# A change to a kernel

A Trainium2 kernel in Tile. Each change is traced through the code before it is run; then its result is given, and at the end why.

## The kernel

This version passes the check below. Parts that the changes do not touch are left out, as marked.

~~~python
from contextlib import ExitStack
import concourse.bass as bass
import concourse.tile as tile
from concourse import mybir
from concourse._compat import with_exitstack
F32 = mybir.dt.float32
I32 = mybir.dt.int32
AF = mybir.ActivationFunctionType
OP = mybir.AluOpType
AX = mybir.AxisListType
P = 128
D = 128
H = 2
C = D // H
MSG = 64
TD = 32
ED = TD + MSG
GT = 4
GE = GT * P
# ... lines 20 to 34 left out
T = 8
CE = T * P
NN = P // H
NQ = 4
GN = NN // NQ
GH = P // NQ
QE = CE // NQ
NC = 104
NG = NQ * NC
EW = ED + 1
BITS = 8
# ... lines 46 to 51 stand in the diff
ROOT = D ** -0.5
LN_EXP = 6
SQRT = 3
# ... lines 55 to 61 stand in the diff
    NB = -(-N // P)
    NP = NB * P
    NF = N // P
    NR = N - NF * P
    EP = next(p for p in range(P, 0, -1) if E % p == 0)
    EC = E // EP
    G = E // GE + NB
    const = ctx.enter_context(tc.tile_pool(name="const", bufs=1))
    dram = ctx.enter_context(tc.tile_pool(name="dram", bufs=1, space=bass.MemoryType.DRAM))
# ... lines 71 to 80 left out
    ident = const.tile([P, P], F32, name="ident")
    nc.vector.tensor_scalar(ident, jp, 0.0, None, op0=OP.is_equal)
    before = const.tile([P, P], F32, name="before")
    nc.vector.tensor_scalar(before, jp, 0.0, None, op0=OP.is_gt)
# ... lines 85 to 92 left out
        nc.sync.dma_start(t, bass.AP(tensor=ap.tensor, offset=ap.offset, ap=[[0, P], [1, n]]))
# ... lines 94 to 98 left out
    order = ctx.enter_context(ExitStack())
    op = order.enter_context(tc.tile_pool(name="order", bufs=1))
    dsti = op.tile([EP, EC], I32, name="dsti")
    nc.sync.dma_start(dsti, dst.rearrange("(p j) -> p j", j=EC))
    srci = op.tile([EP, EC], I32, name="srci")
# ... lines 104 to 110 stand in the diff
    nc.sync.dma_start(xall[:, :NF, :], x[:NF * P, :].rearrange("(b p) d -> p b d", p=P))
    nv = const.tile([P, NB], F32, name="nv")
    nc.vector.memset(nv, 0.0)
    nc.sync.dma_start(nv[:, :NF], node_vec[:NF * P].rearrange("(b p) -> p b", p=P))
    if NR:
        nc.sync.dma_start(nv[:NR, NF:NF + 1], node_vec[NF * P:N].rearrange("(p a) -> p a", a=1))
    wt = {}
    for c, w in ((1, conv1), (2, conv2)):
# ... lines 119 to 130 left out
        nc.vector.tensor_scalar(bqs, bq, 1.0 / C ** 0.5, None, op0=OP.mult)
        wt[c] = (wq, bqs, wkvs, bkvs, we)
    tw = bcast("tw", time_w, TD)
    tb = bcast("tb", time_b, TD)
    bng = column("bng", bn_g)
    bnb = column("bnb", bn_b)
# ... lines 137 to 143 stand in the diff
        nc.scalar.dma_start(flat[:, s:s + n], zeros[:, :n])
    hi_i = op.tile([EP, EC], I32, name="hi_i")
    nc.vector.tensor_scalar(hi_i, dsti, 7, None, op0=OP.arith_shift_right)
    lo_i = op.tile([EP, EC], I32, name="lo_i")
    nc.vector.tensor_scalar(lo_i, dsti, P - 1, None, op0=OP.bitwise_and)
    hi = op.tile([EP, EC], F32, name="hi")
    nc.vector.tensor_copy(hi, hi_i)
    lo1 = op.tile([EP, EC], F32, name="lo1")
    nc.vector.tensor_scalar(lo1, lo_i, 1.0, None, op0=OP.add)
    srcf = op.tile([EP, EC], F32, name="srcf")
    nc.vector.tensor_copy(srcf, srci)
    with tc.tile_pool(name="ow", bufs=2) as ow, tc.tile_pool(name="ops", bufs=1, space=bass.MemoryType.PSUM) as ops:
        per = op.tile([EP, NB], F32, name="per")
        for b in range(NB):
            oh = ow.tile([EP, EC], F32, name="oh")
# ... lines 159 to 181 left out
        rows = const.tile([P, G], I32, name="rows")
        nc.vector.tensor_scalar(rows, blk, float(P), row, op0=OP.mult, op1=OP.add)
# ... lines 184 to 186 left out
        fresh = const.tile([P, G], F32, name="fresh")
# ... lines 188 to 190 left out
        for b in range(NB):
            oh = ow.tile([EP, EC], F32, name="oh")
            nc.vector.tensor_scalar(oh, hi, float(b), None, op0=OP.is_equal)
            run = ow.tile([EP, EC], F32, name="run")
            nc.vector.tensor_tensor_scan(run, ones[:EP, 0:1].to_broadcast([EP, EC]), oh, off[:, b:b + 1],
                                         OP.mult, OP.add)
            hit = ow.tile([EP, EC], F32, name="hit")
            nc.vector.tensor_mul(hit, run, oh)
# ... lines 199 to 205 stand in the diff
        pq = psum.tile([P, GE], F32, name="pq", tag="pq")
        nc.tensor.matmul(pq[:, :n * P], wq, hT, start=True, stop=True)
        qs = work.tile([P, 4, P], F32, name="qs", tag="qs")
# ... lines 209 to 211 left out
        kv = work.tile([P, 4, w], F32, name=f"kv{c}", tag="kv")
# ... lines 213 to 220 left out
    with tc.tile_pool(name="pw", bufs=2) as pw, tc.tile_pool(name="pps", bufs=2, space=bass.MemoryType.PSUM) as pps:
        for b0 in range(0, NB, 4):
# ... lines 223 to 231 left out
    with tc.tile_pool(name="rw", bufs=3) as rwp:
# ... lines 233 to 246 left out
    srcs = const.tile([P, G, GT], I32, name="srcs")
    dloc = const.tile([P, G, GT], F32, name="dloc")
    def encode(r, kv, work):
        def t3(name):
            return work.tile([P, GT, TD], F32, name=name)
        shape = [P, GT, TD]
# ... lines 253 to 265 left out
        nc.vector.tensor_scalar(h, z, COS[-1], None, op0=OP.mult)
        for a in COS[-2:0:-1]:
            nc.vector.scalar_tensor_tensor(h, h, a, z, op0=OP.add, op1=OP.mult)
        nc.scalar.activation(r[:, :, :TD], h, AF.Copy, bias=COS[0])
    def conv(c, kv_d, qt_d, agg_d):
        we = wt[c][4]
# ... lines 272 to 278 stand in the diff
            p_pt = cs.enter_context(tc.tile_pool(name=f"p_pt{c}", bufs=2, space=bass.MemoryType.PSUM))
            p_av = cs.enter_context(tc.tile_pool(name=f"p_av{c}", bufs=1, space=bass.MemoryType.PSUM))
# ... lines 281 to 286 left out
            def front(g):
# ... lines 288 to 297 left out
                nc.gpsimd.indirect_dma_start(out=qt, out_offset=None, in_=qt_d,
                                             in_offset=bass.IndirectOffsetOnAxis(ap=rowsg, axis=0))
                kv = load.tile([P, GT, w], F32, name="kv")
                for t in range(GT):
                    nc.gpsimd.indirect_dma_start(out=kv[:, t, :], out_offset=None, in_=kv_d,
                                                 in_offset=bass.IndirectOffsetOnAxis(ap=srcs[:, g, t:t + 1], axis=0))
# ... lines 304 to 327 left out
            def back(g, qt, kve, kt, mask):
# ... lines 329 to 337 left out
                mp = work.tile([P, H], F32, name="mp")
# ... lines 339 to 345 left out
                keep = work.tile([P, H], F32, name="keep")
# ... lines 347 to 350 left out
                for h in range(H):
                    nc.scalar.activation(s[:, h, :], s[:, h, :], AF.Exp, bias=neg[:, h:h + 1],
                                         accum_out=sums[:, h:h + 1])
                    pp = p_pt.tile([P, GT, P], F32, name="pp")
# ... lines 355 to 375 left out
                nc.gpsimd.indirect_dma_start(out=agg_d, out_offset=bass.IndirectOffsetOnAxis(ap=rowsg, axis=0),
                                             in_=res, in_offset=None)
# ... lines 378 to 381 left out
    conv(1, kv1_d, qt1_d, agg1_d)
    with ExitStack() as bs:
# ... lines 384 to 390 stand in the diff
            nc.sync.dma_start(a[:, :n], agg1_d[b0 * P:(b0 + n) * P, :].rearrange("(b p) d -> p b d", p=P))
            nc.vector.tensor_add(a[:, :n], a[:, :n], skip[:, b0:b0 + n])
            pt = pps.tile([P, GE], F32, name="pt")
            for i in range(n):
                nc.tensor.transpose(pt[:, i * P:(i + 1) * P], a[:, i, :], ident)
            nc.scalar.copy(hT[:, b0 * P:(b0 + n) * P], pt[:, :n * P])
        mu = one.tile([P, 1], F32, name="mu")
        nc.vector.tensor_reduce(mu, hT[:, :N], AX.X, OP.add)
        nc.vector.tensor_scalar(mu, mu, 1.0 / N, None, op0=OP.mult)
        nc.vector.tensor_scalar(hT, hT, mu, None, op0=OP.subtract)
# ... lines 401 to 409 left out
        for b0 in range(0, NB, 4):
# ... lines 411 to 415 left out
    with tc.tile_pool(name="ln", bufs=2) as ln:
        nb = 7
        for b0 in range(0, NB, nb):
            n = min(nb, NB - b0)
            shape = [P, n, D]
# ... lines 421 to 443 left out
def load_features(nc, pl, x, node_vec):
    N = x.shape[0]
    NF = N // P
    NR = N - NF * P
    rows = pl.rows = pl.hT[:, :NF * (1 + D)].rearrange("p (b d) -> p b d", d=1 + D)
    pl.cuts = list(zip(range(0, NF, 12), [*range(12, NF, 12), NF]))
    nc.sync.dma_start(pl.times, node_vec[:NF * P].rearrange("(p b) -> p b", b=NF))
    for i, (b0, b1) in enumerate(pl.cuts):
        nc.sync.dma_start(rows[:, b0:b1, 1:], x[:NF * P, :].rearrange("(p b) d -> p b d", b=NF)[:, b0:b1])
        if i == 0:
            nc.sync.dma_start(pl.rest[:NR, 1:], x[NF * P:N, :])
            nc.sync.dma_start(pl.rest[:NR, 0:1], node_vec[NF * P:N].rearrange("(p a) -> p a", a=1))
def pass_features(nc, pl, dram, N):
    NF = pl.rows.shape[1]
    pl.xv_d = dram.tile([N, 1 + D], F32, name="xv_d")
    to = pl.xv_d[:NF * P, :].rearrange("(p b) d -> p b d", b=NF)
    for i, (b0, b1) in enumerate(pl.cuts):
# ... lines 461 to 465 left out
def room(nc, pl, const, c, w, brief=None):
    wq, wk = ((brief or const).tile([P, D], F32, name=f"{name}{c}") for name in ("fwq", "fwk"))
    web, ws = (const.tile([P, D], F32, name=f"{name}{c}") for name in ("fwe", "fws"))
    bq, bk = (const.tile([P, 1], F32, name=f"{name}{c}") for name in ("fbq", "fbk"))
    nc.gpsimd.memset(web[ED:], 0.0)
    pl.raw[c] = (wq, wk, web, bq, bk)
    pl.web[c] = web
    pl.ws[c] = ws
    return ((wq, w["Wq"]), (wk, w["Wk"]), (web[:ED], w["We"]), (bq, w["bq"].rearrange("(p a) -> p a", a=1)),
            (bk, w["bk"].rearrange("(p a) -> p a", a=1)), (web[ED:EW], w["bv"].rearrange("(a d) -> a d", a=1)),
            (ws, w["Ws"]))
def load_column(eng, const, name, ap):
    t = const.tile([P, 1], F32, name=name)
    eng.dma_start(t, ap.rearrange("(p a) -> p a", a=1))
    return t
def broadcast(nc, const, name, ap, n):
    t = const.tile([P, n], F32, name=name)
    nc.sync.dma_start(t, bass.AP(tensor=ap.tensor, offset=ap.offset, ap=[[0, P], [1, n]]))
    return t
def load_others(nc, pl, const, conv2, bn_g, bn_b):
    for i, (to, ap) in enumerate(pl.later):
# ... lines 487 to 489 left out
    pl.bs2 = broadcast(nc, const, "fbs2", conv2["bs"], D)
    yield
    pl.bng = load_column(nc.sync, const, "fbng", bn_g)
    pl.bnb = load_column(nc.sync, const, "fbnb", bn_b)
    yield
def matrices(nc, pl, c, const, bank, brief=None):
    wq, wk, web, bq, bk = pl.raw[c]
    turned = []
    for i, w in enumerate((wq, wk, web)):
        pt = bank()
        nc.tensor.transpose(pt, w, pl.ident)
        t = (brief or const).tile([P, P], F32, name=f"ftr{c}{i}")
        if i < 2:
            nc.scalar.copy(t, pt)
        else:
            nc.vector.memset(t, 0.0)
            nc.vector.tensor_copy(t[:, :ED], pt[:, :ED])
            nc.vector.tensor_copy(t[:, ED:EW], bk)
        turned.append(t)
        yield
    wqt, wkt, wett = turned
    for i, kt in enumerate((wkt, wett)):
        for h in range(H):
            r = slice(h * C, (h + 1) * C)
            pm = bank()
            nc.tensor.matmul(pm, wqt[r, :], kt[r, :], start=True, stop=True)
            a = const.tile([P, P], F32, name=f"fm{c}{h}{i}")
            nc.scalar.activation(a, pm, AF.Copy, scale=-1.0 / C ** 0.5)
            pb = bank()
            nc.tensor.matmul(pb[:, 0:1], kt[r, :], bq[r, :], start=True, stop=True)
            b = const.tile([P, 1], F32, name=f"fb{c}{h}{i}")
            nc.vector.tensor_scalar(b, pb[:, 0:1], -1.0 / C ** 0.5, None, op0=OP.mult)
            pl.mats[c].append((a, b))
            yield
    if c == 0:
        pl.mats[c].append((pl.ws[0], pl.bs1))
def codes(nc, pl, const, mw, bank):
    cn = mw.tile([P, P], F32, name="fcn")
    nc.vector.memset(cn, 0.0)
    bits = mw.tile([P, BITS], I32, name="fnbits")
    nc.vector.tensor_tensor(bits, pl.lanes.to_broadcast([P, BITS]), pl.bitm, OP.bitwise_and)
    nc.vector.tensor_scalar(cn[:, ED:ED + BITS], bits, 0.0, APART, op0=OP.not_equal, op1=OP.mult)
# ... lines 532 to 539 stand in the diff
        pg = bank()
        pl.step = nc.tensor.matmul(pg, a, fT, start=True, stop=True)
        if i == 2 * H:
            skip = work.tile([P, GE], F32, name="fskip", tag="fskip", bufs=1)
            nc.scalar.activation(skip, pg, AF.Identity, bias=b)
            nc.scalar.dma_start(pl.skip_d[:, b0 * GE:(b0 + 1) * GE], skip)
        elif i < H:
            nc.scalar.activation(o[:, :, i, 0], pg, AF.Identity, bias=b)
        else:
            nc.vector.scalar_tensor_tensor(
                o[:, :, i - H, 1].rearrange("p (b n) -> p b n", n=P), pg.rearrange("p (b n) -> p b n", n=P), b,
                pl.code[:, None, :].to_broadcast([P, GE // P, P]), op0=OP.add, op1=OP.add)
# ... lines 552 to 573 stand in the diff
    N = x.shape[0]
    E = dst.shape[0]
    NP = pl.NP
    hT = pl.hT
    ident, wv, web, tw, tb = pl.ident, pl.wv, pl.web, pl.tw, pl.tb
    const = ctx.enter_context(tc.tile_pool(name="fconst", bufs=1))
    dram = ctx.enter_context(tc.tile_pool(name="fdram", bufs=1, space=bass.MemoryType.DRAM))
    h_d = dram.tile([N + NN, D], F32, name="h_d")
    hn_d = dram.tile([N, D], F32, name="hn_d")
    at_round = [0]
    stats = const.tile([P, -(-N // GE), 6], F32, name="fstats")
# ... lines 585 to 591 stand in the diff
        if k == NC - 1:
            return range(2 * g - 3, 2 * g + 1)
        return range(max(2 * g - 1, 0 if k == 0 else -1), 2 * g + 2 + (k == g == 0))
    whole = (E - (NC - 1) * CE) // P
    qpi = const.tile([P, 1], F32, name="qpi")
    nc.vector.memset(qpi, HALF_PI)
    eps = const.tile([NN, 1], F32, name="feps")
    nc.vector.memset(eps, EPS)
    place_of = pl.place_of
# ... lines 601 to 606 left out
    def targets():
        aside = pw.tile([P, GE // P, P], F32, name="fhr", bufs=2)
        none, spare, lane = aside[:, 0, :NC], aside[:, 1, :NC], aside[:, 2, :NQ]
        nc.vector.tensor_copy(lane[:, 0:1], pl.lanes)
        nc.vector.memset(lane[:, 1:2], 0.0)
        for i in range(1, NQ):
            nc.vector.tensor_scalar(lane[:, 2:3], lane[:, 0:1], GH * i - 0.5, -float(GH), op0=OP.is_gt, op1=OP.mult)
            nc.vector.tensor_add(lane[:, 1:2], lane[:, 1:2], lane[:, 2:3])
        nc.vector.tensor_add(lane[:, 3:4], lane[:, 0:1], lane[:, 1:2])
        own = lane[:, 3:4]
        nbq = pl.nbf[:, :NG].rearrange("a (c i) -> a c i", i=NQ)
        away = const.tile([1, 3, NQ, NC], F32, name="faway")
        for i in range(NQ):
            nc.vector.tensor_sub(away[:, 0, i], nbq[:, :, i], nbq[:, :, 0])
        nc.vector.tensor_sub(away[:, 1].rearrange("a i c -> a c i"), pl.nbf[:, 1:].rearrange("a (c i) -> a c i", i=NQ), nbq)
        nc.vector.tensor_scalar(away[:, 1], away[:, 1], 0.0, None, op0=OP.max)
        past = const.tile([1, NQ, NC], F32, name="fpast")
# ... lines 624 to 629 stand in the diff
                nc.tensor.matmul(pg[q * GH:(q + 1) * GH, i, :NC], pl.ones[0:1, :GH], away[:, i, q], start=True, stop=True)
        nc.vector.tensor_scalar(none, pg[:, 1, :NC], float(H), own, op0=OP.mult, op1=OP.is_le)
        nc.vector.tensor_scalar(target, pg[:, 0, :NC], float(H), own, op0=OP.mult, op1=OP.add)
        last = pl.bank()[:, :3]
        nc.tensor.matmul(last, pl.ones[0:1], pl.nbf[:, NQ * (NC - 4):NQ * (NC - 1):NQ], start=True, stop=True)
        own = aside[:, 2, NQ:NQ + 3]
        nc.vector.scalar_tensor_tensor(own, none[:, NC - 4:NC - 1], AWAY, target[:, NC - 4:NC - 1], op0=OP.mult, op1=OP.add)
        nc.vector.scalar_tensor_tensor(own, last, float(H), own, op0=OP.mult, op1=OP.add)
        for i in range(2):
            nc.vector.tensor_scalar(closing[:, i], own[:, i:i + 2], -float(H * base(NC - 3 + i)), None, op0=OP.add)
        nc.vector.tensor_scalar(spare, pg[:, 2, :NC], float(H), lane[:, 0:1], op0=OP.mult, op1=OP.add)
        nc.vector.tensor_sub(spare, spare, target)
        nc.vector.tensor_mul(spare, spare, none)
        nc.vector.tensor_add(target, target, spare)
    AHEAD = 4
# ... lines 645 to 649 left out
    def conv(c, extra, first_blocks=None):
        cs = ExitStack()
        load = cs.enter_context(tc.tile_pool(name=f"fload{c}", bufs=6 if c else AHEAD + 3))
        work = cs.enter_context(tc.tile_pool(name=f"fwork{c}", bufs=2))
        small = cs.enter_context(tc.tile_pool(name=f"fsmall{c}", bufs=3))
        p_tr = cs.enter_context(tc.tile_pool(name=f"fp_tr{c}", bufs=4, space=bass.MemoryType.PSUM))
        p_s = cs.enter_context(tc.tile_pool(name=f"fp_s{c}", bufs=2 if c else 1, space=bass.MemoryType.PSUM))
        p_a = cs.enter_context(tc.tile_pool(name=f"fp_a{c}", bufs=2, space=bass.MemoryType.PSUM))
        pl.bank = lambda: p_tr.tile([P, GE], F32, name="fpg", tag="tr")
# ... lines 659 to 664 left out
        ring = cs.enter_context(tc.tile_pool(name=f"fring{c}", bufs=1))
# ... lines 666 to 672 left out
        def send(n=1):
            for _ in range(min(n, len(outgoing))):
                to, rows = outgoing.pop(0)
# ... lines 676 to 678 left out
        def fetch(k):
            s = ch[k] = Plan()
            s.behind = ch.get(k - 1)
# ... lines 682 to 684 left out
            for j in range(NQ * k, NQ * k + NQ):
                lo, hi = bounds(j)
# ... lines 687 to 695 stand in the diff
            if c:
                nc.sync.dma_start(s.f[:, :T * EC], ea_d[k])
            elif k < NC - 1:
                nc.sync.dma_start(s.e[:, :, attr], edge_attr_64[k * CE:(k + 1) * CE, :].rearrange("(t p) d -> p t d", p=P))
            else:
                e0 = k * CE + whole * P
                nc.vector.memset(s.e[:, whole:], 0.0)
                nc.sync.dma_start(s.e[:, :whole, attr], edge_attr_64[k * CE:e0, :].rearrange("(t p) d -> p t d", p=P))
# ... lines 704 to 707 left out
            if c == 0:
                s.skip = load.tile([P, NN], F32, name="fsk", bufs=AHEAD + 4)
                nc.sync.dma_start(s.skip, pl.skip_d[:, s.to])
            if c:
# ... lines 712 to 714 left out
                nc.sync.dma_start(s.r, res_d[s.to, :])
                send()
        def mark(k):
            e = ch[k].e
            bits = small.tile([P, T, BITS], I32, name="fbits")
            nc.vector.tensor_tensor(bits, pl.dsts[:, :, k:k + 1].to_broadcast([P, T, BITS]),
                                    pl.bitm[:, None, :].to_broadcast([P, T, BITS]), OP.bitwise_and)
            nc.vector.tensor_scalar(e[:, :, ED:ED + BITS], bits, 0.0, None, op0=OP.is_equal)
# ... lines 723 to 728 stand in the diff
                row = nc.gpsimd.indirect_dma_start(
                    out=f[:, t, :D + 1 - c], out_offset=None, in_=(h_d[:N, :] if k < RAW else hn_d) if c else pl.xv_d,
                    in_offset=bass.IndirectOffsetOnAxis(ap=pl.srcs[:, t, k:k + 1], axis=0))
                if behind is not None:
                    tc.add_manual_dep(row.ins, behind.ins.name, together, reason="the row gathers of a chunk keep TensorE's pace")
                    behind = None
        shape = [P, T, TD]
        def lead(k):
            return 3 if c else AHEAD
        def yield_first(bring):
            if not c:
                bring(range(T))
                return
            bring(range(5))
            bring(range(5, T), pl.step)
            first_blocks()
# ... lines 745 to 751 stand in the diff
        def encode(k):
            s = ch[k]
            if not args:
                args.append(work.tile([P, 2, T, TD], F32, name="farg"))
            arg = args[0][:, len(args) - 1]
            args.append(k)
            rel = work.tile([P, T], F32, name="frel")
            nc.vector.tensor_sub(rel, s.x[:, :, 0], pl.ew[:, :, k])
# ... lines 760 to 779 left out
        def turn_rows(k, u):
# ... lines 781 to 785 left out
            px = p_tr.tile([P, GE], F32, name="fpx", tag="tr")
# ... lines 787 to 793 left out
        def turn_terms(k, u, copy=nc.scalar.copy):
# ... lines 795 to 804 left out
        def score(k, bank=None):
# ... lines 806 to 842 left out
            s.pt = work.tile([P, GE], F32, name="fpt")
# ... lines 844 to 850 left out
        def gather_sums(k, bank=None):
# ... lines 852 to 889 left out
        def finish_turn(k, copy=nc.vector.tensor_copy):
            s = ch[k]
            for i, r in enumerate((slice(P, 2 * P), slice(0, P))):
                if fixed(k):
                    nc.tensor.matmul(s.po[:, i], s.behind.a[:, r], s.sel[:, 0], start=True, stop=False)
                    step = nc.tensor.matmul(s.po[:, i], s.a[:, r], s.sel[:, 1], start=False, stop=True)
                else:
                    step = nc.tensor.transpose(s.po[:, i], s.a[:, r], s.sel[:, 0])
# ... lines 898 to 914 left out
        def complete(k):
# ... lines 916 to 929 left out
            nc.vector.scalar_tensor_tensor(res, po[:NN, 0], 1.0, s.r, op0=OP.mult, op1=OP.add, accum_out=mean)
            nc.vector.tensor_scalar(mean, mean, -1.0 / D, None, op0=OP.mult)
            off = small.tile([NN, 1], F32, name="foff")
            nc.vector.tensor_scalar(off, mean, ROOT, None, op0=OP.mult)
            var = small.tile([NN, 1], F32, name="fvar")
            sq = small.tile([NN, D], F32, name="fsq")
            nc.scalar.activation(sq, res, AF.Square, bias=off, scale=ROOT, accum_out=var)
            done.append((s.to, res, mean, var))
# ... lines 938 to 944 stand in the diff
            for _ in range(n):
                next(gen, None)
        with cs, tc.manual_schedule():
# ... lines 948 to 951 left out
            for k in range(-lead(-NC), NC - 2):
                def on(j):
                    return 0 <= j < NC
                coming = [j for j in range(k + lead(k - 1), k + lead(k) + 1) if on(j)]
# ... lines 956 to 962 stand in the diff
                    send()
                elif not coming:
# ... lines 965 to 967 left out
                elif k < -1 and c:
                    for t in range(0, T, 2):
# ... lines 970 to 979 left out
                step = turn_weights(k - 1) if on(k - 1) else None
# ... lines 981 to 992 left out
                if on(k - 2):
                    step = finish_turn(k - 2)
                if k >= -1 and not filling:
                    bring((3,), step)
                step = turn_in(k + 1, 0) if on(k + 1) else None
# ... lines 998 to 1001 left out
                step = turn_in(k + 1, 1) if on(k + 1) else None
# ... lines 1003 to 1116 left out
            for _ in extra:
                pass
            for rows in done:
                store(*rows)
# ... lines 1121 to 1128 stand in the diff
            rows = turned_rows(b0)
            nc.vector.bn_stats(stats[:, b0], hT[:, r0:r0 + n])
            yield
            put_rows(h_d, b0, *rows)
            yield
        def turned_rows(b0, rows=None):
            r0 = b0 * GE
            n = -(-min(GE, N - r0) // P)
            pt = pl.bank().rearrange("p (b d) -> p b d", d=P)
            for i in range(n):
                step = nc.tensor.transpose(pt[:, i], hT[:, r0 + i * P:r0 + (i + 1) * P], ident)
            if rows is None:
                rows = pw.tile([P, GE // P, P], F32, name="fhr", bufs=2)
            nc.vector.tensor_copy(rows[:, :n], pt[:, :n])
            return rows, step
        def put_rows(to, b0, rows, step):
            r0 = b0 * GE
            n = min(GE, N - r0)
            full = n // P
            if full:
                nc.sync.dma_start(to[r0:r0 + full * P, :].rearrange("(b p) d -> p b d", p=P), rows[:, :full])
            left = n - full * P
            for a, b in ((0, left // 16 * 16), (left // 16 * 16, left)):
                if a < b:
                    nc.sync.dma_start(to[r0 + full * P + a:r0 + full * P + b, :], rows[a:b, full])
            return step
        def put_last(r0, n):
# ... lines 1156 to 1163 left out
            if full < nb:
                nc.scalar.copy(rows[:n - full * P, full], pt[:n - full * P, full])
# ... lines 1166 to 1169 left out
        def rest():
            def second():
# ... lines 1172 to 1178 stand in the diff
                for _ in range(2):
                    next(others, None)
                    yield
            yield from others
            needs = [max(k for k in range(NC - 1) if bounds(NQ * k)[0] < (b0 + 1) * GE) for b0 in blocks[:-2]]
            for b0, k in enumerate(needs):
                while at_round[0] < 3 + k:
                    yield
# ... lines 1187 to 1190 left out
        with tc.manual_schedule():
# ... lines 1192 to 1234 left out
            with tc.tile_pool(name="fpp2", bufs=3, space=bass.MemoryType.PSUM) as pp, tc.manual_schedule():
                pl.bank = lambda: pp.tile([P, GE], F32, name="fpg")
# ... lines 1237 to 1241 left out
                pb = pp.tile([P, 2, P], F32, name="fpb", bufs=1)
# ... lines 1243 to 1253 left out
def tile_gnn_resnorm(ctx: ExitStack, tc: tile.TileContext, x, src, dst, edge_attr_64, edge_weight, node_vec,
                     time_w, time_b, conv1, conv2, bn_g, bn_b, out):
    nc = tc.nc
    N = x.shape[0]
    E = src.shape[0]
    keep = ctx.enter_context(tc.tile_pool(name="keep", bufs=1))
    made = ctx.enter_context(tc.tile_pool(name="made", bufs=1, space=bass.MemoryType.DRAM))
    nbs = keep.tile([1, NG], I32, name="nbs")
    oki = keep.tile([1, 1], I32, name="oki")
    got = Plan()
    with tc.tile_pool(name="plan", bufs=1) as pl, tc.tile_pool(name="planw", bufs=2) as mw, \
            tc.tile_pool(name="planp", bufs=2, space=bass.MemoryType.PSUM) as pp, tc.manual_schedule():
        left = E - (NC - 1) * CE
        NP = got.NP = -(-(N + NN) // GE) * GE
        got.hT = keep.tile([P, NP], F32, name="fhT")
        nc.gpsimd.memset(got.hT[:, N // P * (1 + D):], 0.0)
# ... lines 1270 to 1275 stand in the diff
        drows = pl.tile([NC, CE + 1], I32, name="drows")
        nc.gpsimd.memset(drows[96:, left:], PAD)
        srows = pl.tile([NC, CE], I32, name="srows")
        nc.gpsimd.memset(srows[96:, left:], 0)
        erows = pl.tile([NC, CE], F32, name="erows")
        nc.gpsimd.memset(erows[96:, left:], 0.0)
        def rows(eng, to, flat, n, parts=((0, 96), (96, NC - 1)), end=None):
            for r0, r1 in parts:
                eng.dma_start(to[r0:r1], bass.AP(tensor=flat.tensor, offset=flat.offset + r0 * CE, ap=[[CE, r1 - r0], [1, n]]))
            if end or end is None and len(parts) > 1:
                eng.dma_start(to[NC - 1:, :left], flat[(NC - 1) * CE:].rearrange("(a e) -> a e", a=1))
        for eng, r0, r1 in ((nc.sync, 0, 48), (nc.scalar, 48, 96), (nc.scalar, 96, NC - 1)):
# ... lines 1288 to 1301 stand in the diff
        nc.gpsimd.iota(jpp, pattern=[[1, P]], base=0, channel_multiplier=-1)
        lane_i = keep.tile([P, 1], I32, name="lane_i")
        nc.gpsimd.iota(lane_i, pattern=[[0, 1]], base=0, channel_multiplier=1)
        bitm = got.bitm = keep.tile([P, BITS], I32, name="fbitm")
        nc.gpsimd.memset(bitm[:, 0:1], PAD)
        for i in range(1, BITS):
            nc.gpsimd.memset(bitm[:, i:i + 1], 1 << (i - 1))
# ... lines 1309 to 1324 stand in the diff
        def columns(t, to):
            if t.dtype != F32:
                f = mw.tile([NC, CE], F32, name="rowf")
                nc.vector.tensor_copy(f, t[:, :CE])
                t = f
            for t0 in range(0, T, 4):
                pt = pp.tile([P, 4, NC], F32, name="fpx")
# ... lines 1332 to 1350 stand in the diff
        prior = pl.tile([1, NC, NQ], F32, name="prior")
        nc.vector.memset(prior[:, 0:1, 0:1], -1.0)
        nc.vector.tensor_copy(prior[:, :, 1:], py[:, :NQ - 1, :NC].rearrange("a i c -> a c i"))
        nc.vector.tensor_copy(prior[:, 1:, 0], py[:, NQ - 1, :NC - 1])
        at = starts.rearrange("a c i -> a (c i)")
        ahead = prior.rearrange("a c i -> a (c i)")
        nbf = got.nbf = keep.tile([1, NG + 1], F32, name="nbf")
        first = NG - NQ
        nc.vector.memset(nbf[:, 0:1], 0.0)
        nc.vector.tensor_tensor_scan(nbf[:, 1:first], most[:, 1:first], at[:, 1:first], 0.0, OP.add, OP.min)
# ... lines 1361 to 1372 stand in the diff
        nc.vector.tensor_scalar(edge[:, 2:3], ends[:, 0, 0:1], N - P + 0.5, None, op0=OP.is_lt)
        nc.vector.scalar_tensor_tensor(most[:, 0:NQ], ends[:, 0], 0.0, nbf[:, first:NG], op0=OP.add, op1=OP.is_ge,
                                       accum_out=edge[:, 3:4])
        nc.vector.scalar_tensor_tensor(most[:, 0:NQ - 1], ends[:, 1, :NQ - 1], 0.0, nbf[:, first + 1:NG], op0=OP.add,
                                       op1=OP.is_lt, accum_out=edge[:, 4:5])
        for i, (of, limit, op) in enumerate(((nbf[:, first - 1:first], N - NN - GN - 0.5, OP.is_lt),
                                             (nbf[:, first - NQ:first - NQ + 1], N - NN + 0.5, OP.is_gt),
                                             (nbf[:, first - 1:first], N - GN + 0.5, OP.is_gt),
                                             (at[:, first:first + 1], N - NN - 0.5, OP.is_lt),
# ... lines 1382 to 1417 stand in the diff
    got.nbs = nbs
    ok = nc.values_load(oki[0:1, 0:1], min_val=0, max_val=1)
# ... lines 1420 to 1426 stand in the diff
    import numpy as np
    import concourse.bacc as bacc
    nc = bacc.Bacc("TRN2", target_bir_lowering=False, num_devices=1)
    given, args = {}, {}
    for name, a in arrays.items():
        a = np.ascontiguousarray(a)
        given[f"in_{name}"] = a
        args[name] = nc.dram_tensor(f"in_{name}", a.shape, mybir.dt.from_np(a.dtype), kind="ExternalInput").ap()
# ... lines 1435 to 1445 left out
~~~

## The check

Each version is built for the chip and then run in the instruction-level simulator with its race detector on. The run must end, and the outputs must be finite and agree with the reference within bounds. A version can fail by a data race, a semaphore race, a deadlock, NaN or inf, wrong values, a read of memory that it has not written, or a refusal by the build. The simulator fills memory that was never written with NaN and refuses most reads of bytes that still belong to an earlier tile. Tile gives a tile its slot at its first write; tiles of one tag take their slots in the order in which the code first writes them, while other ready work may be reordered; a deadlock over slots is found when the kernel is built.

## Change 1, to the kernel above

~~~diff
--- before.py
+++ after.py
@@ -46,6 +46,8 @@
 PAD = 1 << 13
 EC = ED + 2 * BITS
 FW = 1 + D + EC
+RING = 7
+EARLY = 2
 APART = 2.0 ** 120
 AWAY = 2.0 ** 20
 HIGHEST = 2.0 ** 119
@@ -55,7 +57,7 @@
 SWITCH = NC - 3
 @with_exitstack
 def general(ctx: ExitStack, tc: tile.TileContext, x, src, dst, edge_attr_64, edge_weight, node_vec,
-            time_w, time_b, conv1, conv2, bn_g, bn_b, out):
+            time_w, time_b, conv1, conv2, bn_g, bn_b, out, room, columns):
     nc = tc.nc
     N = x.shape[0]
     E = src.shape[0]
@@ -104,7 +106,7 @@
     nc.sync.dma_start(srci, src.rearrange("(p j) -> p j", j=EC))
     ew = op.tile([EP, EC], F32, name="ew")
     nc.sync.dma_start(ew, edge_weight.rearrange("(p j) -> p j", j=EC))
-    xall = const.tile([P, NB, D], F32, name="xall")
+    xall, skip = (room[:, i * NB * D:(i + 1) * NB * D].rearrange("p (b d) -> p b d", d=D) for i in range(2))
     if NR:
         nc.vector.memset(xall[:, NF, :], 0.0)
         nc.sync.dma_start(xall[:NR, NF, :], x[NF * P:N, :])
@@ -137,7 +139,7 @@
     flat = rec_d.rearrange("(p r) d -> p (r d)", p=P)
     span = G * GE // P * RW
     step = RW * GT * (-(-64 // GT))
-    zeros = op.tile([P, step], F32, name="zeros")
+    zeros = columns[:, :step]
     nc.gpsimd.memset(zeros, 0.0)
     for s in range(0, span, step):
         n = min(step, span - s)
@@ -199,7 +201,6 @@
             nc.vector.tensor_add(posf, posf, hit)
         pos = op.tile([EP, EC], I32, name="pos")
         nc.vector.tensor_copy(pos, posf)
-    skip = const.tile([P, NB, D], F32, name="skip")
     def project(c, b0, n, hT, kv_d, qt_d, work, psum):
         wq, bqs, wkvs, bkvs, _ = wt[c]
         w = 2 * D + (c == 1)
@@ -272,7 +273,7 @@
         w = 2 * D + (c == 1)
         with ExitStack() as cs:
             load = cs.enter_context(tc.tile_pool(name=f"load{c}", bufs=3))
-            work = cs.enter_context(tc.tile_pool(name=f"work{c}", bufs=3))
+            work = cs.enter_context(tc.tile_pool(name=f"work{c}", bufs=2))
             state = cs.enter_context(tc.tile_pool(name=f"state{c}", bufs=2))
             p_tr = cs.enter_context(tc.tile_pool(name=f"p_tr{c}", bufs=3, space=bass.MemoryType.PSUM))
             p_s = cs.enter_context(tc.tile_pool(name=f"p_s{c}", bufs=2, space=bass.MemoryType.PSUM))
@@ -384,7 +385,7 @@
         one = bs.enter_context(tc.tile_pool(name="bn1", bufs=1))
         pw = bs.enter_context(tc.tile_pool(name="bnw", bufs=2))
         pps = bs.enter_context(tc.tile_pool(name="bnp", bufs=2, space=bass.MemoryType.PSUM))
-        hT = one.tile([P, NP], F32, name="hT")
+        hT = columns[:, :NP]
         for b0 in range(0, NB, 4):
             n = min(4, NB - b0)
             a = pw.tile([P, 4, D], F32, name="a")
@@ -532,8 +533,10 @@
     nc.vector.tensor_scalar(cn[:, ED + BITS:EC], bits, 0.0, APART, op0=OP.is_equal, op1=OP.mult)
     pt = bank()
     nc.tensor.transpose(pt, cn, pl.ident)
+    yield
     pl.code = const.tile([P, P], F32, name="fcode")
     nc.vector.tensor_copy(pl.code, pt)
+    yield
 def tables(nc, pl, c, fT, b0, work, bank):
     o = work.tile([P, GE, H, 2], F32, name="fo", tag="fo", bufs=1)
     for i, (a, b) in enumerate(pl.mats[c]):
@@ -552,22 +555,59 @@
         if i == 2 * H - 1:
             nc.scalar.dma_start(pl.tab_d[c][:, b0 * GE:(b0 + 1) * GE], o)
         yield
-def turn_features(nc, pl, mp, N):
+def turn_features(nc, pl, bank, N):
     xT = pl.xT
     NF = pl.rows.shape[1]
-    nc.vector.memset(xT[:, N:], 0.0)
     lanes = xT[:, :NF * P].rearrange("d (p b) -> d b p", b=NF)
     for b0 in range(0, NF, 4):
         n = min(4, NF - b0)
-        px = mp.tile([P, 4, P], F32, name="fpx")
+        px = bank().rearrange("p (i n) -> p i n", n=P)
         for i in range(n):
             nc.tensor.transpose(px[:, i], pl.rows[:, b0 + i, 1:], pl.ident)
-        eng = nc.scalar.copy if b0 // 4 % 2 else nc.vector.tensor_copy
-        eng(lanes[:, b0:b0 + n], px[:, :n])
+        nc.scalar.copy(lanes[:, b0:b0 + n], px[:, :n])
+        yield
     if N > NF * P:
-        px = mp.tile([P, 4, P], F32, name="fpx")
+        px = bank().rearrange("p (i n) -> p i n", n=P)
         nc.tensor.transpose(px[:, 0], pl.rest[:, 1:], pl.ident)
-        nc.vector.tensor_copy(xT[:, NF * P:N], px[:, 0, :N - NF * P])
+        nc.scalar.copy(xT[:, NF * P:N], px[:, 0, :N - NF * P])
+        yield
+def split_rows(pl, slot):
+    f = pl.ring[:, slot % RING]
+    return (f, f[:, :T * EC].rearrange("p (t d) -> p t d", d=EC),
+            f[:, T * EC:].rearrange("p (t d) -> p t d", d=1 + D))
+def pick_times(nc, pl, pool, bank, srows, node_vec):
+    N = node_vec.shape[0]
+    NA = -(-N // P)
+    hi_i = pool.tile([EARLY, CE], I32, name="fhi")
+    nc.vector.tensor_scalar(hi_i, srows[:EARLY], 7, None, op0=OP.arith_shift_right)
+    hi = pool.tile([EARLY, CE], F32, name="fhif")
+    nc.vector.tensor_copy(hi, hi_i)
+    lo_i = pool.tile([P, T, EARLY], I32, name="flo")
+    nc.vector.tensor_scalar(lo_i, pl.srcs[:, :, :EARLY], P - 1, None, op0=OP.bitwise_and)
+    lo = pool.tile([P, T, EARLY], F32, name="flof")
+    nc.vector.tensor_copy(lo, lo_i)
+    lane = pool.tile([P, 1], F32, name="flane")
+    nc.vector.tensor_copy(lane, pl.lanes)
+    one = pool.tile([EARLY, EARLY, NA], F32, name="fone")
+    nc.vector.tensor_copy(one, pl.ident[:EARLY, :EARLY, None].to_broadcast([EARLY, EARLY, NA]))
+    yield
+    for k in range(EARLY):
+        times = split_rows(pl, k)[2]
+        for u in range(T // 4):
+            pb = bank()
+            nc.tensor.matmul(pb[:NA], one[:, k], hi[:, u * GE:(u + 1) * GE], start=True, stop=True)
+            oh = pool.tile([NA, GE], F32, name="foh", bufs=2)
+            nc.vector.tensor_scalar(oh, pb[:NA], lane[:NA], None, op0=OP.is_equal)
+            yield
+            pc = bank().rearrange("p (i n) -> p i n", n=P)
+            for i in range(4):
+                nc.tensor.matmul(pc[:, i], oh[:, i * P:(i + 1) * P], pl.hours, start=True, stop=True)
+            for i in range(4):
+                t = u * 4 + i
+                junk = pool.tile([P, P], F32, name="fjunk", bufs=2)
+                nc.vector.scalar_tensor_tensor(junk, pl.place_of, lo[:, t, k:k + 1], pc[:, i], op0=OP.is_equal,
+                                               op1=OP.mult, accum_out=times[:, t, 0:1])
+            yield
 @with_exitstack
 def ordered(ctx: ExitStack, tc: tile.TileContext, pl, x, dst, edge_attr_64, conv2, bn_g, bn_b, out):
     nc = tc.nc
@@ -585,7 +625,7 @@
     res_d = dram.tile([NP, D], F32, name="res_d")
     ea_d = dram.tile([NC, P, T * EC], F32, name="ea_d")
     et_d = dram.tile([NC, EC, CE], F32, name="et_d")
-    xT = pl.xT = const.tile([P, NP], F32, name="fxT")
+    xT = pl.xT
     def bounds(j):
         return max(0, N - GN * (NG - j)), min(N - GN if j % NQ else N - NN, GN * j)
     def window(k, g):
@@ -624,6 +664,7 @@
         nc.vector.tensor_add(past, away[:, 0], away[:, 1])
         for q in range(NQ):
             nc.vector.tensor_sub(away[:, 2, q], past[:, NQ - 1], past[:, q])
+        yield
         pg = pl.bank().rearrange("p (i c) -> p i c", c=P)
         for i in range(3):
             for q in range(NQ):
@@ -687,9 +728,7 @@
                 s.nb.append(lo if lo == hi else N - GN * (NG - j) if j >= NG - NQ else
                             nc.sync.value_load(pl.nbs[0:1, j:j + 1], min_val=lo, max_val=hi))
             s.to = slice(base(k), base(k) + NN) if k >= NC - 3 else bass.ds(s.nb[0], NN)
-            s.f = load.tile([P, T * FW], F32, name="ff")
-            s.e = s.f[:, :T * EC].rearrange("p (t d) -> p t d", d=EC)
-            s.x = s.f[:, T * EC:].rearrange("p (t d) -> p t d", d=1 + D)
+            s.f, s.e, s.x = split_rows(pl, k + c * NC)
             attr = slice(TD, ED)
             if k == NC - 1:
                 nc.vector.memset(s.x[:, whole:], 0.0)
@@ -723,6 +762,8 @@
             nc.vector.tensor_scalar(e[:, :, ED + BITS:], bits, float(NN), None, op0=OP.min)
         def gather(k, rows, behind=None):
             f = ch[k].x
+            if c == 0 and k < EARLY:
+                return
             for t in rows:
                 if k == NC - 1 and t > whole:
                     continue
@@ -745,7 +786,8 @@
         def hide(n):
             step = None
             for b0 in hidden[:n]:
-                step = put_rows(hn_d, b0, *turned_rows(b0, small.tile([P, GE // P, P], F32, name="fhn", bufs=4)))
+                rows = small.tile([P, GE // P, P], F32, name="fhn", bufs=2) if b0 % 2 else None
+                step = put_rows(hn_d, b0, *turned_rows(b0, rows))
             del hidden[:n]
             return step
         args, turned = [], []
@@ -938,7 +980,7 @@
         def store(to, res, mean, var):
             nc.scalar.activation(var, var, AF.Ln, bias=eps)
             nc.scalar.activation(var, var, AF.Exp, scale=-0.5)
-            o = small.tile([NN, D], F32, name="fout", bufs=6)
+            o = small.tile([NN, D], F32, name="fout", bufs=4)
             nc.vector.tensor_scalar(o, res, mean, var, op0=OP.add, op1=OP.mult)
             outgoing.append((out[to, :], o))
         def pull(gen, n):
@@ -956,7 +998,7 @@
                 filling = c and k == -1
                 def bring(rows, behind=None):
                     for j in coming:
-                        gather(j, rows, behind)
+                        gather(j, rows, behind if c or j >= RING else None)
                 for j in coming:
                     fetch(j)
                 if not c:
@@ -1121,8 +1163,6 @@
             send(len(outgoing))
     NT = NP // GE
     with tc.tile_pool(name="fpw", bufs=2) as pw:
-        with tc.tile_pool(name="ftp", bufs=3, space=bass.MemoryType.PSUM) as mp, tc.manual_schedule():
-            turn_features(nc, pl, mp, N)
         def pass_rows(b0):
             r0 = b0 * GE
             n = min(GE, N - r0)
@@ -1172,7 +1212,7 @@
                 yield from load_others(nc, pl, const, conv2, bn_g, bn_b)
                 yield from matrices(nc, pl, 1, const, lambda: pl.bank()[:, :P])
             others = second()
-            targets()
+            yield from targets()
             yield
             for b0 in range(1, NT):
                 yield from tables(nc, pl, 0, xT[:, b0 * GE:(b0 + 1) * GE], b0, pw, lambda: pl.bank())
@@ -1270,6 +1310,10 @@
         got.rest = keep.tile([P, 1 + D], F32, name="fxrest")
         nc.gpsimd.memset(got.rest[96:], 0.0)
         got.times = keep.tile([P, N // P], F32, name="fnv")
+        got.ring = keep.tile([P, RING, T * FW], F32, name="fring")
+        got.xT = keep.tile([P, NP], F32, name="fxT")
+        got.hours = pl.tile([-(-N // P), P], F32, name="fhours")
+        nc.gpsimd.memset(got.hours[32:], 0.0)
         got.raw, got.web, got.ws, got.mats = {}, {}, {}, ([], [])
         got.tab_d = [made.tile([P, NP, H, 2], F32, name=f"tab{c}_d") for c in (0, 1)]
         got.skip_d = made.tile([P, NP], F32, name="skip_d")
@@ -1288,14 +1332,17 @@
             rows(eng, srows, src, CE, ((r0, r1),))
         rows(nc.scalar, srows, src, CE, (), True)
         rows(nc.scalar, drows, dst, CE + 1)
+        load_features(nc, got, x, node_vec)
+        for to, ap in room(nc, got, keep, 0, conv1, pl):
+            nc.scalar.dma_start(to, ap)
+        got.bs1 = load_column(nc.scalar, keep, "fbs1", conv1["bs"])
         tail = pl.tile([1, 2, NQ], I32, name="tail")
         for i, at in enumerate((-3 * P - 1, P)):
             nc.scalar.dma_start(tail[:, i, :NQ - i], bass.AP(tensor=dst.tensor, offset=dst.offset + (NC - 1) * CE + at,
                                                              ap=[[1, 1], [QE, NQ - i]]))
-        load_features(nc, got, x, node_vec)
-        for to, ap in room(nc, got, keep, 0, conv1, pl):
-            nc.scalar.dma_start(to, ap)
-        got.bs1 = load_column(nc.scalar, keep, "fbs1", conv1["bs"])
+        x0 = pl.tile([P, GE // P, D], F32, name="fx0")
+        nc.sync.dma_start(x0, x[:GE, :].rearrange("(b p) d -> p b d", p=P))
+        rows(nc.sync, erows, edge_weight, CE)
         got.wv = [keep.tile([P, D], F32, name=f"fwv{c}") for c in (0, 1)]
         got.later = [*room(nc, got, keep, 1, conv2), (got.wv[1], conv2["Wv"])]
         jpp = pl.tile([P, P], I32, name="fjp")
@@ -1309,16 +1356,23 @@
         got.lanes = lane_i
         got.place_of = keep.tile([P, P], F32, name="fplace")
         nc.gpsimd.iota(got.place_of, pattern=[[1, P]], base=0, channel_multiplier=0, allow_small_or_imprecise_dtypes=True)
+        nc.gpsimd.memset(got.xT[:, N:], 0.0)
         ident = got.ident = keep.tile([P, P], F32, name="fident")
         nc.vector.tensor_scalar(ident, jpp, 0.0, None, op0=OP.is_equal)
         ones = got.ones = keep.tile([P, P], F32, name="pones")
         nc.vector.memset(ones, 1.0)
         most = pl.tile([1, NG], F32, name="most")
         nc.vector.memset(most, float(GN))
+        small = [t[:, i] for t in (pp.tile([P, 4, P], F32, name=f"fpt{j}", bufs=1) for j in range(3)) for i in range(4)]
+        fresh = iter(small)
         def bank():
-            return pp.tile([P, P], F32, name="fpt")
+            return next(fresh)
         def wide():
             return pp.tile([P, GE], F32, name="fpx")
+        def aside():
+            return pp.tile([P, GE], F32, name="ftm")
+        def turning():
+            return pp.tile([P, GE], F32, name="fxp", bufs=1)
         srcs = got.srcs = keep.tile([P, T, NC], I32, name="fsrcs")
         ew = got.ew = keep.tile([P, T, NC], F32, name="few")
         dsts = got.dsts = keep.tile([P, T, NC], I32, name="fdsts")
@@ -1332,19 +1386,35 @@
                 for i in range(4):
                     nc.tensor.transpose(pt[:, i], t[:, (t0 + i) * P:(t0 + i + 1) * P], ident[:NC, :NC])
                 nc.vector.tensor_copy(to[:, t0:t0 + 4], pt)
+        def step(gen, n=1):
+            for _ in range(n):
+                next(gen, None)
         columns(srows, srcs)
+        for k in range(EARLY):
+            to = split_rows(got, k)[2]
+            for t in range(T):
+                nc.gpsimd.indirect_dma_start(out=to[:, t, 1:], out_offset=None, in_=x,
+                                             in_offset=bass.IndirectOffsetOnAxis(ap=srcs[:, t, k:k + 1], axis=0))
         passed = pass_features(nc, got, made, N)
+        hours = pick_times(nc, got, pl, aside, srows, node_vec)
+        code = codes(nc, got, keep, mw, bank)
+        turned = turn_features(nc, got, turning, N)
+        mats = matrices(nc, got, 0, keep, bank, pl)
+        step(hours)
+        step(code)
         picked = pl.tile([NC, 2 * NQ], F32, name="picked")
         for i in range(NQ):
             nc.vector.tensor_copy(picked[:, i:i + 1], drows[:, i * QE:i * QE + 1])
             nc.vector.tensor_copy(picked[:, NQ + i:NQ + i + 1], drows[:, (i + 1) * QE - P - 1:(i + 1) * QE - P])
-        next(passed)
-        px = pp.tile([1, NQ, P], F32, name="ppick", bufs=1)
-        py = pp.tile([1, NQ, P], F32, name="ppick2", bufs=1)
+        px = aside()[:1].rearrange("a (i n) -> a i n", i=NQ)
+        py = aside()[:1].rearrange("a (i n) -> a i n", i=NQ)
         for i in range(NQ):
             nc.tensor.matmul(px[:, i, :NC], picked[:, i:i + 1], ident[:NC, :NC], start=True, stop=True)
         for i in range(NQ):
             nc.tensor.matmul(py[:, i, :NC], picked[:, NQ + i:NQ + i + 1], ident[:NC, :NC], start=True, stop=True)
+        step(passed)
+        step(code)
+        step(turned, 2)
         starts = pl.tile([1, NC + 1, NQ], F32, name="starts")
         nc.vector.memset(starts[:, NC:], float(N))
         nc.vector.tensor_copy(starts[:, :NC], px[:, :, :NC].rearrange("a i c -> a c i"))
@@ -1361,12 +1431,19 @@
         for i in range(NQ + 1):
             nc.vector.memset(nbf[:, first + i:first + i + 1], float(N - NN + GN * i))
         nc.vector.tensor_copy(nbs, nbf[:, :NG])
-        next(passed)
+        step(hours)
+        step(passed)
+        step(turned)
+        step(mats, 2)
         edge = pl.tile([1, 11], F32, name="edge")
         nc.vector.scalar_tensor_tensor(most[:, :first], ahead[:, :first], 0.0, nbf[:, :first], op0=OP.add, op1=OP.is_ge,
                                        accum_out=edge[:, 0:1])
         nc.vector.tensor_sub(most, at[:, 2:NG + 2], ahead)
         nc.vector.tensor_scalar(most, most, float(P) - 0.5, 0.0, op0=OP.is_gt, op1=OP.add, accum_out=edge[:, 1:2])
+        step(passed)
+        step(hours)
+        step(turned, 2)
+        step(hours)
         ends = pl.tile([1, 2, NQ], F32, name="ends")
         nc.vector.tensor_copy(ends[:, 0], tail[:, 0])
         nc.vector.tensor_copy(ends[:, 1, :NQ - 1], tail[:, 1, :NQ - 1])
@@ -1382,36 +1459,44 @@
                                              (nbf[:, first - NQ * 2:first - NQ * 2 + 1], N - 2 * NN + 0.5, OP.is_gt),
                                              (nbf[:, first - NQ * 3:first - NQ * 3 + 1], N - 3 * NN + 0.5, OP.is_gt))):
             nc.vector.tensor_scalar(edge[:, 5 + i:6 + i], of, limit, None, op0=op)
-        next(passed)
+        step(mats)
+        for _ in passed:
+            pass
+        step(turned)
         down = pl.tile([NC, CE], F32, name="down")
         nc.vector.tensor_tensor(down, drows[:, 1:], drows[:, :CE], OP.is_lt)
         worst = pl.tile([NC, 1], F32, name="worst")
         nc.vector.tensor_reduce(worst, down, AX.X, OP.add)
-        for _ in passed:
-            pass
-        pb = pp.tile([1, 1], F32, name="pb", tag="one", bufs=1)
+        step(mats, 2)
+        pb = small[0][0:1, 0:1]
         nc.tensor.matmul(pb, worst, ones[:NC, 0:1], start=True, stop=True)
         wrong = pl.tile([1, 1], F32, name="wrong")
         nc.vector.tensor_copy(wrong, pb)
-        x0 = pl.tile([P, GE // P, D], F32, name="fx0")
-        nc.scalar.dma_start(x0, x[:GE, :].rearrange("(b p) d -> p b d", p=P))
-        rows(nc.scalar, erows, edge_weight, CE)
         tot = pl.tile([1, 1], F32, name="tot")
         nc.vector.tensor_reduce(tot, edge, AX.X, OP.add)
         nc.vector.tensor_add(tot, tot, wrong)
         nc.vector.tensor_scalar(oki, tot, 0.0, None, op0=OP.is_equal)
-        columns(drows, dsts)
-        for _ in matrices(nc, got, 0, keep, bank, pl):
+        for _ in mats:
             pass
-        codes(nc, got, keep, mw, bank)
         pt = wide()
         for i in range(GE // P):
             nc.tensor.transpose(pt[:, i * P:(i + 1) * P], x0[:, i], ident)
         xT0 = pl.tile([P, GE], F32, name="fxT0")
         nc.vector.tensor_copy(xT0, pt)
-        for _ in tables(nc, got, 0, xT0, 0, mw, wide):
+        step(turned)
+        columns(drows, dsts)
+        table = tables(nc, got, 0, xT0, 0, mw, wide)
+        step(table, 4)
+        step(turned)
+        step(hours)
+        columns(erows, ew)
+        step(table)
+        step(hours)
+        step(turned)
+        for _ in hours:
+            step(turned)
+        for _ in turned:
             pass
-        columns(erows, ew)
         got.tw = broadcast(nc, keep, "ftw", time_w, TD)
         got.tb = broadcast(nc, keep, "ftb", time_b, TD)
         nc.sync.dma_start(got.wv[0], conv1["Wv"])
@@ -1420,7 +1505,8 @@
     with tc.If(ok > 0):
         ordered(tc, got, x, dst, edge_attr_64, conv2, bn_g, bn_b, out)
     with tc.If(ok < 1):
-        general(tc, x, src, dst, edge_attr_64, edge_weight, node_vec, time_w, time_b, conv1, conv2, bn_g, bn_b, out)
+        general(tc, x, src, dst, edge_attr_64, edge_weight, node_vec, time_w, time_b, conv1, conv2, bn_g, bn_b, out,
+                got.ring.rearrange("p k w -> p (k w)"), got.xT)
 _PRE = "L0_gnn_"
 _WEIGHTS = [m + n for n in ("q", "k", "v", "e", "s") for m in "Wb" if m + n != "be"]
 def launch_program(arrays):
~~~

### Trace

1. The diff, hunk by hunk.
- Constants: `RING = 7`, `EARLY = 2`.
- `general`: gains `room` and `columns`. `xall` and `skip` become views of `room`, `zeros` and `hT` views of `columns`; `work{c}` goes from 3 to 2 buffers.
- `codes`: two yields.
- `turn_features`: takes `bank`, loses the memset of `xT[:, N:]`, all copies on ScalarE, yields.
- New `split_rows` (views of `pl.ring`) and new `pick_times` (tiles `fhi`, `fhif`, `flo`, `flof`, `flane`, `fone`, `foh`, `fjunk`; reads `pl.hours`).
- `ordered`: `xT` comes from the plan; `targets` yields once; `fetch` takes ring slot `k + c * NC`; `gather` returns for `c == 0 and k < EARLY`.
- `hide` uses two tags; `fout` goes from 6 to 4 buffers; `bring` drops `behind` for early chunks; `ftp` is gone.
- `tile_gnn_resnorm`: new `fring`, `fxT`, `fhours`; DMAs reordered; PSUM tags `fpt0..2`, `fpx`, `ftm`, `fxp`; generators interleaved; early row gathers.
- The call of `general` passes the ring and `xT`.

2. Ring shapes. FW = 1+128+112 = 241, so a slot is 8*241 = 1928 floats. `f[:, T * EC:]` is 1928-896 = 1032 = 8*129 floats, which fits `d=1 + D`. The first part is 896 = 8*112. Shapes agree. The ring takes 7*1928*4 = 53,984 bytes per partition, the same as the seven `ff` buffers of conv 0 that it replaces.

3. Ring reuse. Conv 0 chunk 0 is in slot 0, chunk 50 in slot 1, chunk 103 in slot 5. Conv 1 chunk 0 is at 104 % 7 = 6, whose last user was chunk 97; chunk 1 is in slot 0, last used by chunk 98. Does a write come in code before the old chunk's last read? In conv 0, chunk j displaces j-7, exactly the distance of the former 7-buffer pool. In conv 1 the distance grows from 6 to 7. The pool version placed a first write only after every reader of the displaced tile; in this loop those readers also stand earlier in code than the `fetch` that overwrites them, and Tile orders overlapping accesses of one tile. No fault.

4. Early chunks. `gather` skips chunks 0 and 1 in conv 0. Who writes their 1032 floats? Columns 1: come from `nc.gpsimd.indirect_dma_start(out=to[:, t, 1:], ..., in_=x, ...)` for t = 0..7, k = 0..1, after `columns(srows, srcs)` has filled `srcs`. Column 0 comes only from `accum_out=times[:, t, 0:1]` in `pick_times`. Trips: k=0 gives u=0 (t 0..3) and u=1 (t 4..7), likewise for k=1, so all 16 columns are produced. `fetch` for k=0 writes only `s.e[:, :, attr]`, so it does not overwrite them. The coverage closes; the values depend on `pick_times`.

5. Operands of `pick_times`. `hi_i` reads `srows[:EARLY]`, rows 0 and 1, loaded by the DMA of rows 0..47. `lo_i` reads `pl.srcs`, written by `columns`. `lane` copies `pl.lanes`, an iota. `one` copies `pl.ident[:2, :2, None]`, written before. The first matmul has K=2, lhsT `one[:, k]` [2, NA] and rhs [2, 512], one bank of output. `oh` is a one-hot over node blocks. The second matmul is `nc.tensor.matmul(pc[:, i], oh[:, i * P:(i + 1) * P], pl.hours, start=True, stop=True)`: K = NA rows of `oh` against all NA rows of `hours`, meant to hold `node_vec` block by block. The final VectorE instruction has one PSUM tensor input, `pc[:, i]`, which the Trainium skill's PSUM page allows (at most one).

6. Who writes `hours`? The creation is `got.hours = pl.tile([-(-N // P), P], F32, name="fhours")`, followed by `nc.gpsimd.memset(got.hours[32:], 0.0)`. That zeroes rows from 32 up, a preparation for a load of all of `node_vec`. Is that load anywhere? The DMAs from `node_vec` in `load_features` go to `pl.times` and `pl.rest[:NR, 0:1]`, and that function is printed in full and has no hunk. `pick_times` uses `node_vec` only for `N = node_vec.shape[0]`. The hunk around `load_features(nc, got, x, node_vec)` adds `x0` and `erows` DMAs, none to `hours`. The name is new, so an unchanged omitted line would not fill it, and the hunk offsets add up with no unlisted insertion: the hunks on either side of `load_features` both stand at +1. So rows 0..31 of `fhours` have no writer.

7. Consequence. At k=0, u=0, i=0 the matmul streams all NA rows of `hours`, rows 0..31 included. The one-hot does not mask them: zero times the NaN fill is NaN. Even without NaN, blocks from 32 up would yield time zero. `step(hours)` reaches this read at its third step in the plan phase, before the `If` that picks `ordered` or `general`. It is unconditional and no schedule avoids it.

8. PSUM in the plan phase. `fpx` 2, `ftm` 2, `fxp` 1, `fpt0..2` 3: eight banks, exactly the eight that exist. `fresh` has 12 pieces: `codes` takes 1, `matrices` takes 3 transposes plus 4*2 = 8, total 12, so `next(fresh)` never runs out. `pb` reuses `small[0]`, the `codes` piece, whose copy into `fcode` comes in the second `step(code)`, earlier in the code. The groups are single `start=True, stop=True` matmuls, so clearing a bank's written bits loses nothing.

9. Slots of `aside`. `px` and `py` are the two `ftm` buffers; the first `step(hours)` stops before any bank. The second `step(hours)` follows `prior` and `starts`, the reads of `py` and `px`, so the buffers are free. No deadlock there.

10. `turn_features` and `xT`. The tail is now zeroed by `nc.gpsimd.memset(got.xT[:, N:], 0.0)`, and `for _ in turned` drains the generator before the plan ends. Table block 0 uses `xT0`, as before. `yield from targets()` fits `targets` now being a generator.

11. `general`. `room` has 7*1928 = 13,496 columns against 2*NB*128. N is not printed, so this cannot be totalled; with node bases bounded by 416*16 = 6656 the need would be 13,312, which fits. `zeros` and `hT` use `columns` at separate times and Tile orders them by overlap.

12. Weighing. Ring reuse, bank counts and generator order hold. The only fault found is certain: the second matmul of `pick_times` reads rows 0..31 of `fhours`, which nothing writes. NaN would spread from it into `times` and conv 0, but the first event is the read of unwritten SBUF. The forecast is a failure by a read of memory never written.

Verdict before the run: it reads memory that it has not written, or goes out of bounds (chance of passing: 3 in 100).

### Result

The version read memory that it had not written, or went out of bounds.

~~~text
RuntimeError: Attempt to read data for sbuf tensor fhours_80 (id: 13) accessed memory that's partially uninitialized
~~~

## Trying a fix

Steps 6 and 7 found this fault: `fhours_80` in the message is the `fhours` tile, and "partially uninitialized" fits a tile zeroed only from row 32. The second matmul of `pick_times` reads rows 0 to 31. The missing load of `node_vec` belongs in `load_features`.

~~~diff
--- before.py
+++ after.py
@@ -450,4 +450,7 @@
     pl.cuts = list(zip(range(0, NF, 12), [*range(12, NF, 12), NF]))
     nc.sync.dma_start(pl.times, node_vec[:NF * P].rearrange("(p b) -> p b", b=NF))
+    nc.sync.dma_start(pl.hours[:NF], node_vec[:NF * P].rearrange("(b p) -> b p", p=P))
+    if NR:
+        nc.sync.dma_start(pl.hours[NF:NF + 1, :NR], node_vec[NF * P:N].rearrange("(a p) -> a p", a=1))
     for i, (b0, b1) in enumerate(pl.cuts):
         nc.sync.dma_start(rows[:, b0:b1, 1:], x[:NF * P, :].rearrange("(p b) d -> p b d", b=NF)[:, b0:b1])
~~~

The two loads fill every full block row and the first NR columns of the last row; the earlier memset leaves its tail zero, provided NF is at least 32. Row b then holds nodes 128*b onward, as the high and low bits of `srcs` require. No tile or PSUM bank is added. The remaining risk is a fault that the NaN read hid, such as a race in the shared ring or a wrong value. Chance of passing: 86 in 100.

The patched version passed the check.

The pass confirms that the named read is gone and that nothing it hid shows in the check; the patched version was not run on a chip. The patch cures the fault: the node times reach the lookup. It adds two loads and takes back no part of the change. The forecast's condition that NF is at least 32 rests on an N that is not printed. No other printed place needs the same repair.

## Why change 1 failed

The deciding rule, that bytes must be written before a read, comes from the check. Before the change no lookup tile existed: conv 0 fetched column 0 of chunks 0 and 1 together with their rows, by the gather from `pl.xv_d`, which the new early return in `gather` skips.

A chip would be harmed too: by the code, the selected row would supply stale SBUF bytes or a zero as the time column of those chunks.

The trace in hindsight. Steps 6 and 7 decided it, and they hold: a search of the printed writes for one into `got.hours`, then the read that lies ahead of the `If`. Recounting gives 53,984 bytes for the ring, 12 `fpt` pieces, 8 PSUM banks, and slots 0, 1, 5, 6 and 0 in step 3. Step 11 rested on N, which is not printed, and took 6656 nodes as an assumed bound. The patched version keeps the ring, the bank split and the generator order unchanged, so its pass settles those doubts of steps 3, 8 and 9 for the check. Whether `general` ran is not shown. The trace named no second fault.

To carry over. When a change adds a lookup tile and a partial memset that prepares it, find the write, a DMA or any other, that fills the remaining rows before they are read. A parameter such as `node_vec` that is passed only for its shape loads nothing.
